# A change to a kernel

A Trainium2 kernel in Tile. Each change is traced through the code before it is run; then its result is given, and at the end why.

## The inputs

From the reference program:

~~~python
kernel_name = 'mk_decoder_preln_d1_seqx_r4_9d57a5'
~~~

The reference program's inputs, by name, type and shape:

~~~text
x: float32 [8, 256, 1024]
ctx_4096: float32 [8, 256, 1024]
L0_attn_Win: float32 [128, 1024]
L0_attn_bin: float32 [128]
L0_attn_ln1_w: float32 [4, 128]
L0_attn_ln1_b: float32 [4, 128]
L0_attn_phz_re: float32 [4, 128]
L0_attn_phz_im: float32 [4, 128]
L0_attn_lc_re: float32 [4, 128]
L0_attn_lc_im: float32 [4, 128]
L0_attn_sc_lin: float32 [4, 128]
L0_attn_ln2_w: float32 [4, 128]
L0_attn_ln2_b: float32 [4, 128]
L0_attn_W1: float32 [4, 512, 128]
L0_attn_b1: float32 [4, 512]
L0_attn_W2: float32 [4, 128, 512]
L0_attn_b2: float32 [4, 128]
L0_attn_lnl_w: float32 [128]
L0_attn_lnl_b: float32 [128]
L0_attn_Wout: float32 [1024, 128]
L0_attn_bout: float32 [1024]
L0_xattn_conv_w: float32 [1, 2, 7]
L0_xattn_bn_gamma: float32 [1]
L0_xattn_bn_beta: float32 [1]
L0_ffn_gate_w: float32 [1024, 8]
L0_ffn_expert_w: float32 [8, 1024, 1024]
~~~

## The kernel

This version passes the check below. Parts that the changes do not touch are left out, as marked.

~~~python
import itertools
from contextlib import ExitStack
import concourse.bass as bass
import concourse.tile as tile
from concourse import mybir
from concourse.masks import make_identity
from concourse._compat import with_exitstack
F32 = mybir.dt.float32
U8 = mybir.dt.uint8
I32 = mybir.dt.int32
AF = mybir.ActivationFunctionType
ALU = mybir.AluOpType
AX = mybir.AxisListType
P = 128
B, S, D = 8, 256, 1024
NT = B * S // P
DEPTH, DIM, DFF = 4, 128, 512
NK = D // P
NCH = 4
CT = 512
E = 8
EPS = 1e-5
TOPC = 154
DROP = S - TOPC
TILES = 4
MORE = B * S // P - TILES
LISTED = 26
ALWAYS = 4
BRANCHES = 8
FAR = 1 << 20
SENT = -3.4028234663852886e38
TINY = 1e-30
TAPS = 7
PARTS = 4
GH = B * NK // PARTS
TRIALS = 5
SHARE = -0.2563
REACH = 0.6
SLOPE = 84.0
_COLS = {}
_at = 0
for _name, _n in (
    ("bin", 1), ("ln1_w", DEPTH), ("ln1_b", DEPTH), ("phz_re", DEPTH), ("phz_im", DEPTH),
    ("lc_re", DEPTH), ("lc_im", DEPTH), ("sc_lin", DEPTH), ("ln2_w", DEPTH), ("ln2_b", DEPTH),
    ("b1", DEPTH * 4), ("b2", DEPTH), ("lnl_w", 1), ("lnl_b", 1),
    ("conv_w", 2 * TAPS), ("bn_gamma", 1), ("bn_beta", 1),
):
    _COLS[_name] = (_at, _n)
    _at += _n
NVEC = _at
@with_exitstack
def decoder_kernel(ctx: ExitStack, tc: tile.TileContext, x_t, x_rows, ctx_t, vecs, win_t, w1_t, w2_t, wout_t,
                   bout, gate_w, expert_w, out):
    nc = tc.nc
    const = ctx.enter_context(tc.tile_pool(name="const", bufs=1))
    until_routed = ctx.enter_context(ExitStack())
    xpool = until_routed.enter_context(tc.tile_pool(name="x", bufs=1, side="right"))
    maskp = ctx.enter_context(tc.tile_pool(name="mask", bufs=1))
    statp = ctx.enter_context(tc.tile_pool(name="stats", bufs=1))
    until_gates = ctx.enter_context(ExitStack())
    psum = until_gates.enter_context(tc.tile_pool(name="psum", bufs=2, space=bass.MemoryType.PSUM))
    tp_bufs, mm_bufs, st_bufs = 2, 3, 2
    def ps_tp():
        return psum.tile([P, CT], F32, tag="tp", name="ps_tp", bufs=tp_bufs)
    def ps_mm():
        return psum.tile([P, CT], F32, tag="mm", name="ps_mm", bufs=mm_bufs)
    def ps_st():
        return psum.tile([P, CT], F32, tag="st", name="ps_st", bufs=st_bufs)
    psum_cols = until_gates.enter_context(tc.tile_pool(name="psum_cols", bufs=1, space=bass.MemoryType.PSUM))
    shared = psum_cols.tile([P, 16, 32], F32, name="ps_cols")
    places = itertools.cycle(range(16))
    def ps_cols():
        return shared[:, next(places), :]
    ident = const.tile([P, P], F32, name="ident")
    make_identity(nc, ident)
    ones = const.tile([P, P], F32, name="ones")
    nc.gpsimd.memset(ones, 1.0)
    mean_x = const.tile([P, P], F32, name="mean_x")
    nc.gpsimd.memset(mean_x, 1.0 / D)
    mean_w = const.tile([P, 1], F32, name="mean_w")
    nc.gpsimd.memset(mean_w, 1.0 / DIM)
    root = const.tile([P, NT // NCH], F32, name="minus_half")
    nc.gpsimd.memset(root, -0.5)
    center = const.tile([P, P], F32, name="center")
    nc.vector.tensor_scalar(center, ident, 1.0 / DIM, None, ALU.subtract)
    eps_t = const.tile([P, 1], F32, name="eps_t")
    nc.gpsimd.memset(eps_t, EPS)
    upper = const.tile([P, P], F32, name="upper")
    nc.gpsimd.memset(upper, 1.0)
    nc.gpsimd.affine_select(out=upper, in_=upper, pattern=[[1, P]], compare_op=ALU.is_gt, fill=0.0,
                            base=0, channel_multiplier=-1)
    def numbered(name, pattern, n, base=0, step=1, pool=const):
        i = pool.tile([P, n], I32, name=f"{name}_i")
        nc.gpsimd.iota(i, pattern=pattern, base=base, channel_multiplier=step)
        f = pool.tile([P, n], F32, name=name)
        nc.gpsimd.tensor_copy(f, i)
        return f
    token = numbered("token", [[P, NT]], NT)
    ebase = numbered("ebase", [[TILES * P, E]], E, step=0)
    ejump = numbered("ejump", [[(MORE - TILES) * P, E]], E, base=(E - 1) * TILES * P, step=0)
    dram = ctx.enter_context(tc.tile_pool(name="dram", bufs=1, space=bass.MemoryType.DRAM))
    SLOTS = E * (TILES + MORE) * P
    meta = dram.tile([SLOTS + P, 2], F32, name="meta")
    normed_rows = dram.tile([B * S + P, D], F32, name="normed_rows")
    vec = const.tile([P, NVEC], F32, name="vec")
    nc.scalar.dma_start(out=vec, in_=vecs)
    gw = const.tile([P, NK, E], F32, name="gw")
    nc.scalar.dma_start(out=gw, in_=gate_w)
    bo = const.tile([P, NK], F32, name="bo")
    nc.scalar.dma_start(out=bo, in_=bout)
    def col(name, i=0):
        at, n = _COLS[name]
        return vec[:, at + i : at + i + 1]
    def cols(name):
        at, n = _COLS[name]
        return vec[:, at : at + n]
    xs = [xpool.tile([P, NK, CT], F32, tag=f"x{c}", name=f"x{c}") for c in range(NCH)]
    mean_of = const.tile([P, NT], F32, name="mean_of")
    inv_std = const.tile([P, NT], F32, name="inv_std")
    def over_features(rs):
        rb = ps_st()
        for q in range(4):
            nc.tensor.transpose(rb[:, q * P : (q + 1) * P], rs[:, q : q + 1].to_broadcast([P, P]), ident)
        return rb
    def after(ins, others, reason):
        for o in others:
            tc.add_manual_dep(ins, o.name, mybir.DependencyInfo(
                mybir.DependencyClass.Sync, mybir.DependencyReason.DATA), reason=reason)
    with ExitStack() as early:
        tkp = early.enter_context(tc.tile_pool(name="topk", bufs=1))
        v = nc.vector
        fails = tkp.tile([P, PARTS], F32, name="fails", bufs=1)
        place = tkp.tile([P, 8], F32, name="place", bufs=1)
        for r in range(8):
            nc.gpsimd.memset(place[:, r : r + 1], float(r + 1))
        power = tkp.tile([P, GH], F32, name="power", bufs=1)
        nc.gpsimd.memset(power, 0.5)
        def signs(n):
            return float(S - 2 * n)
        def load_ctx(hb):
            ctx_h = tkp.tile([P, GH, S], F32, tag="ctx", name="ctx", bufs=2)
            for q in range(GH // 4):
                b, g = divmod(hb * (GH // 4) + q, 2)
                nc.sync.dma_start(out=ctx_h[:, 4 * q : 4 * q + 4, :].rearrange("p j c -> p (j c)"),
                                  in_=ctx_t[b, g])
            return ctx_h
        ctxs = []
        def search(hb):
            ctx_h = ctxs[hb] if hb < len(ctxs) else load_ctx(hb)
            def small(name, n=1, dt=F32):
                shape = [P, GH] if n == 1 else [P, GH, n]
                return tkp.tile(shape, dt, tag=f"tk_{name}", name=f"tk_{name}", bufs=2)
            def pair(name, dt=F32):
                return tkp.tile([P, 2, GH], dt, tag=f"tk_{name}", name=f"tk_{name}", bufs=2)
            st = small("st", 6)
            for i in range(GH):
                v.bn_stats(st[:, i, :], ctx_h[:, i, :])
            sd = small("sd")
            v.tensor_scalar(sd, st[:, :, 2], 2.0 / S, TINY, ALU.mult, ALU.add)
            nc.gpsimd.tensor_tensor(sd, sd, power, ALU.pow)
            trial = pair("trial")
            ends = tkp.tile([P, 2, 2, GH], F32, tag="tk_ends", name="tk_ends", bufs=2)
            v.scalar_tensor_tensor(trial[:, 0], sd, -SHARE, st[:, :, 1], ALU.mult, ALU.subtract)
            v.scalar_tensor_tensor(ends[:, 0, 0], sd, REACH, trial[:, 0], ALU.mult, ALU.add)
            v.scalar_tensor_tensor(ends[:, 0, 1], sd, -REACH, trial[:, 0], ALU.mult, ALU.add)
# ... lines 166 to 168 left out
            for n in range(TRIALS - 1):
                for i in range(GH):
                    junk = tkp.tile([P, S], F32, tag="tkj", name="tkj")
# ... lines 172 to 175 left out
                v.tensor_scalar(is_high, trial[:, 1], signs(DROP), None, ALU.is_le)
                for side, which in enumerate((is_low, is_high)):
                    v.copy_predicated(ends[:, :, side], which.unsqueeze(1).to_broadcast([P, 2, GH]),
                                      trial)
                aim = DROP + (3.5 if n == TRIALS - 2 else 2.5)
                wide, r, w = pair("wide"), small("r"), small("w")
                v.tensor_tensor(wide, ends[:, :, 1], ends[:, :, 0], ALU.subtract)
# ... lines 183 to 190 left out
            for i in range(GH):
                hid = tkp.tile([P, S], F32, tag="hid", name="hid")
# ... lines 193 to 214 left out
            for i in range(GH):
                b, j = divmod(hb * GH + i, NK)
                v.tensor_scalar(mask[:, b, j, :], ctx_h[:, i, :], t[:, i : i + 1], None, ALU.is_ge)
            yield
        waiting = [search(hb) for hb in range(PARTS)]
# ... lines 220 to 234 left out
        smax = statp.tile([P, 2, B, NK], F32, name="smax")
        ssum = statp.tile([P, 2, B, NK], F32, name="ssum")
        def kept_and_dropped(c):
            for u in range(2):
                b = 2 * c + u
                for k in range(NK):
                    src = xs[c][:, k, u * S : (u + 1) * S]
                    comb = statp.tile([P, 2, S], F32, tag="comb", name="comb", bufs=3)
                    for st, (x0, x1, op) in enumerate(((src, mask[:, b, k, :], ALU.mult),
                                                       (src, comb[:, 0, :], ALU.subtract))):
                        nc.vector.tensor_tensor_reduce(comb[:, st, :], x0, x1, 1.0, SENT, op, ALU.max,
                                                       accum_out=smax[:, st, b, k : k + 1])
# ... lines 247 to 249 left out
        def normed_x1(c):
            rb = over_features(inv_std[:, 4 * c : 4 * c + 4])
            for g in range(2):
                o = slice(4 * g, 4 * g + 4)
                nc.vector.tensor_tensor(xs[c][:, o, :], xs[c][:, o, :],
                                        rb.unsqueeze(1).to_broadcast([P, 4, CT]), ALU.mult)
        with ExitStack() as dec:
            wp = dec.enter_context(tc.tile_pool(name="wdec", bufs=1))
            w1 = wp.tile([P, DEPTH, DFF], F32, name="w1")
            w2 = wp.tile([P, DEPTH, DFF // P, DIM], F32, name="w2")
            win = wp.tile([P, NK, DIM], F32, tag="w_io", name="win")
            b1 = wp.tile([P, DEPTH * 4], F32, name="b1f")
            b2 = wp.tile([P, DEPTH], F32, name="b2f")
            turned_w = wp.tile([P, DEPTH, DIM], F32, name="turned_w")
            h = [wp.tile([P, CT], F32, tag=f"h{c}", name=f"h{c}") for c in range(NCH)]
            turn = wp.tile([P, DEPTH, 2, S], F32, name="turn")
            decay = wp.tile([P, DEPTH], F32, name="decay")
            init_a = wp.tile([P, DEPTH], F32, name="init_a")
            init_b = wp.tile([P, DEPTH], F32, name="init_b")
            lp = dec.enter_context(tc.tile_pool(name="lay", bufs=2))
            def line_tile(name):
                return lp.tile([P, CT], F32, tag="y", name=name, bufs=4)
            def columns_std(cols, out_):
                ve = lp.tile([P, 4], F32, tag="ve", name="ve", bufs=4)
                nc.vector.tensor_scalar(ve, cols[:, 0:4], EPS, None, ALU.add)
                nc.gpsimd.tensor_tensor(out_, ve, root, ALU.pow)
            def wide_inverse_std(src, out_):
                acc = None
                for g in range(NK // 2):
                    sq = lp.tile([P, 2, CT], F32, tag="sq", name="sq")
                    nc.scalar.activation(sq, src[:, 2 * g : 2 * g + 2, :], AF.Square)
                    if acc is not None:
                        nc.gpsimd.tensor_tensor(sq, sq, acc, ALU.add)
# ... lines 283 to 290 left out
            def load_x(c):
                for g in range(2):
                    o = slice(4 * g, 4 * g + 4)
                    nc.sync.dma_start(out=xs[c][:, o, :], in_=x_t[c, :, o, :])
            rows = []
            def load_rows(c):
                r = maskp.tile([P, CT // P, D], F32, tag="mask", name="rows")
                nc.sync.dma_start(out=r, in_=x_rows[c])
                mv = lp.tile([P, 4, 2], F32, tag="mv", name="mv")
                for q in range(4):
                    st = lp.tile([P, 2, 6], F32, tag="bn", name="bn", bufs=2)
# ... lines 302 to 305 left out
                ve = lp.tile([P, 4], F32, tag="ve", name="ve", bufs=4)
                nc.vector.tensor_scalar(ve, mv[:, :, 1], EPS, None, ALU.add)
                rs = lp.tile([P, 4], F32, tag="rs0", name="rs0", bufs=4)
                nc.gpsimd.tensor_tensor(rs, ve, root, ALU.pow)
                rows.append(rs)
            load_rows(0)
            load_x(0)
# ... lines 313 to 322 left out
            mask = maskp.tile([P, B, NK, S], U8, tag="mask", name="mask")
            v = nc.vector
            def small(name):
                return wp.tile([P, DEPTH], F32, tag=f"tab_{name}", name=name)
            powers = []
            def phases(some):
# ... lines 329 to 332 left out
                for m, (pc, ps) in enumerate(powers):
                    n = 1 << m
                    lo, hi = slice(0, n), slice(n, 2 * n)
                    tmp = lp.tile([P, 2, 2, S], F32, tag="mi", name="tab_tmp")
# ... lines 337 to 410 left out
            off = wp.tile([P, NK], F32, name="off")
# ... lines 412 to 418 left out
            omm = lp.tile([P, CT], F32, tag="z", name="omm")
# ... lines 420 to 423 left out
            bin_c = wp.tile([P, 1], F32, name="bin_c")
            v.tensor_copy(bin_c, bp[:, 0:1])
            def start(c):
                hps = ps_tp()
                for k in range(NK):
                    nc.tensor.matmul(out=hps, lhsT=win[:, k, :], rhs=xs[c][:, k, :],
                                     start=(k == 0), stop=(k == NK - 1))
                rb = over_features(rows[c])
                rbs = lp.tile([P, CT], F32, tag="z", name="rbs")
                nc.scalar.copy(rbs, rb)
                v.tensor_tensor(h[c], hps, rbs, ALU.mult)
                nc.scalar.activation(h[c], h[c], AF.Identity, bias=bin_c)
            start(0)
            advance(2)
            t16 = wp.tile([P, 16], F32, name="t16")
# ... lines 439 to 455 left out
            def inverse_std(src):
                sq = line_tile("sq1")
                nc.scalar.activation(sq, src, AF.Square)
                st = ps_cols()
                for q in range(4):
                    nc.tensor.matmul(out=st[:, q : q + 1], lhsT=sq[:, q * P : (q + 1) * P], rhs=mean_w,
                                     start=True, stop=True)
                rs = lp.tile([P, 4], F32, tag="rs", name="rs", bufs=4)
                columns_std(st, rs)
                return over_features(rs)
            def both(v, dims):
                return v.unsqueeze(dims).to_broadcast([P, 2, 2, S])
            def recurrence(l, c):
                rb = inverse_std(h[c])
# ... lines 470 to 473 left out
                mi = lp.tile([P, 2, 2, S], F32, tag="mi", name="mi", bufs=2)
# ... lines 475 to 480 left out
                nc.vector.tensor_tensor(mi, mi, both(turn[:, l], 2), ALU.mult)
                return mi
            def second_norm(l, c, mi):
                xc = ps_mm()
# ... lines 485 to 492 left out
                z = lp.tile([P, CT], F32, tag="z", name="z")
                nc.vector.tensor_tensor(z, xc, rbs, ALU.mult)
                return xc, z
            def feedforward(l, c, xc, z):
                fs = []
                for f in range(DFF // P):
# ... lines 499 to 501 left out
                    ft = lp.tile([P, CT], F32, tag="f", name="f", bufs=4)
# ... lines 503 to 508 left out
            def put_out(c):
                at_c = slice(4 * c, 4 * c + 4)
                rb = inverse_std(h[c])
                z = lp.tile([P, CT], F32, tag="z", name="z")
# ... lines 513 to 528 left out
            def weights_out():
                wo = wp.tile([P, NK, DIM], F32, tag="w_io", name="wo")
# ... lines 531 to 536 left out
                wo_mean = wp.tile([P, 1], F32, name="wo_mean")
# ... lines 538 to 543 left out
                bo_mean = wp.tile([P, 1], F32, name="bo_mean")
                v.tensor_reduce(bo_mean, bp[:, 0:NK], AX.X, ALU.add)
                v.tensor_scalar(bo, bo, bo_mean, None, ALU.subtract)
                for g in range(2):
# ... lines 548 to 551 left out
                    off = lp.tile([P, CT], F32, tag="z", name="off")
                    v.tensor_scalar(off, om, 1.0 / DIM, 1.0 / DIM, ALU.mult, ALU.add)
                    v.tensor_tensor(wo[:, o, :].rearrange("p k d -> p (k d)"),
                                    wo[:, o, :].rearrange("p k d -> p (k d)"), off, ALU.subtract)
                return wo, wo_mean, bo_mean
            cells = [(l, c) for l in range(DEPTH) for c in range(NCH)]
            last = len(cells) - NCH
# ... lines 559 to 579 left out
        bad = tkp.tile([P, 1], F32, name="bad", bufs=1)
# ... lines 581 to 583 left out
        any_ = tkp.tile([1, 1], I32, name="any", bufs=1)
        v.tensor_copy(any_, bp[0:1, 0:1])
        wrong = nc.values_load(any_[0:1, 0:1], min_val=0, max_val=P)
    with tc.If(wrong != 0):
        with tc.tile_pool(name="slow", bufs=2) as tkp:
            for b in range(B):
                for g in range(2):
                    raw = tkp.tile([P, 4, S], F32, tag="raw", name="raw", bufs=1)
                    nc.sync.dma_start(out=raw.rearrange("p j c -> p (j c)"), in_=ctx_t[b, g])
                    t = tkp.tile([P, 4, S], F32, tag="tk", name="tk")
                    nc.scalar.mul(t, raw[:, :, ::-1], -1.0)
                    for j in range(4):
                        w = t[:, j, :]
                        left = DROP
                        while left > 0:
                            m8 = tkp.tile([P, 8], F32, tag="m8", name="m8", bufs=4)
# ... lines 600 to 603 left out
                            left -= 8
                    nc.vector.tensor_scalar(mask[:, b, 4 * g : 4 * g + 4, :], t[:, :, ::-1], SENT,
                                            None, ALU.is_gt)
        for c in range(NCH):
            kept_and_dropped(c)
    ep = ctx.enter_context(tc.tile_pool(name="route", bufs=2))
    ROWS = SLOTS // P + 1
    vacant_i = ep.tile([P, ROWS], I32, name="vacant_i", bufs=1)
    nc.gpsimd.iota(vacant_i, pattern=[[1, ROWS]], base=0, channel_multiplier=1)
    vacant = ep.tile([P, ROWS, 2], F32, name="vacant", bufs=1)
    nc.gpsimd.memset(vacant, 0.0)
    nc.gpsimd.tensor_copy(vacant[:, :, 0], vacant_i)
    past = ep.tile([P, ROWS], F32, name="past", bufs=1)
# ... lines 617 to 621 left out
    zero = ep.tile([P, D // 4], F32, name="zero", bufs=1)
# ... lines 623 to 628 left out
    gwm = ep.tile([P, E], F32, name="gwm", bufs=1)
    nc.vector.tensor_copy(gwm, mp[:, 0:E])
    gwc = ep.tile([P, NK, E], F32, name="gwc", bufs=1)
    nc.vector.tensor_tensor(gwc, gw, gwm.unsqueeze(1).to_broadcast([P, NK, E]), ALU.subtract)
    std = ep.tile([P, NT], F32, name="std", bufs=1)
    nc.vector.reciprocal(std, inv_std)
    until_sorted = ExitStack()
    with tc.tile_pool(name="xattn", bufs=2) as cp:
        NC = B * NK
# ... lines 638 to 640 left out
        for base, edge in ((1, 0), (-1, 7)):
            m = cp.tile([P, P], F32, tag=f"sh{edge}", name=f"sh{edge}", bufs=1)
            nc.gpsimd.memset(m, 0.0)
            if base == 1:
                nc.gpsimd.tensor_copy(m[:, 1:P], ident[:, 0 : P - 1])
            else:
                nc.gpsimd.tensor_copy(m[:, 0 : P - 1], ident[:, 1:P])
            nc.gpsimd.memset(m.rearrange("p (g e) -> p g e", e=NK)[:, :, edge : edge + 1], 0.0)
            sh.append(m)
        HALO = TAPS // 2
        lines = []
        for src in (smax, ssum):
            tp = ps_tp()
            nc.tensor.transpose(tp[:, 0:P], src.rearrange("p s b j -> p (s b j)"), ident)
            r = cp.tile([P, P + 2 * HALO], F32, tag="row", name="row")
            nc.vector.tensor_copy(r[:, HALO : HALO + P], tp[:, 0:P])
# ... lines 657 to 665 left out
        z = cp.tile([P, P], F32, name="zc", bufs=1)
        for ch in range(2):
            for k in range(TAPS):
                w = col("conv_w", ch * TAPS + k)
                if ch == 0 and k == 0:
                    nc.vector.tensor_scalar(z, lines[0][:, 0:P], w, None, ALU.mult)
                else:
                    nc.vector.scalar_tensor_tensor(z, lines[ch][:, k : k + P], w, z, ALU.mult, ALU.add)
        half = cp.tile([P, P], F32, name="half", bufs=1)
# ... lines 675 to 678 left out
        def stream_mean(src):
            one = cp.tile([P, 1], F32, tag="one", name="one")
            nc.vector.tensor_reduce(one, src, AX.X, ALU.add)
            mp = ps_st()
            nc.tensor.matmul(out=mp[:, 0:1], lhsT=half, rhs=one, start=True, stop=True)
            got = cp.tile([P, 1], F32, tag="got", name="got")
            nc.vector.tensor_copy(got, mp[:, 0:1])
            return got
        nc.vector.tensor_scalar(z, z, stream_mean(z), None, ALU.subtract)
        zq = cp.tile([P, P], F32, name="zq", bufs=1)
        nc.vector.tensor_tensor(zq, z, z, ALU.mult)
        sd = cp.tile([P, 1], F32, name="bn_sd", bufs=1)
        nc.scalar.activation(sd, stream_mean(zq), AF.Sqrt, bias=eps_t)
        rsd = cp.tile([P, 1], F32, name="bn_rs", bufs=1)
# ... lines 693 to 695 left out
        ga = cp.tile([P, P], F32, name="ga", bufs=1)
# ... lines 697 to 699 left out
        gT = cp.tile([P, 2, B, NK], F32, name="gT", bufs=1)
        nc.vector.tensor_copy(gT.rearrange("p s b j -> p (s b j)"), tp[:, 0:P])
        gd = cp.tile([P, B, NK], F32, name="gd", bufs=1)
        nc.vector.tensor_tensor(gd, gT[:, 0], gT[:, 1], ALU.subtract)
        lg = ep.tile([P, NT, 2 * E], F32, name="lg", bufs=1)
        nc.gpsimd.memset(lg, SENT)
        pay = ep.tile([P, 2, NT, 2], F32, name="pay", bufs=1)
        for m in range(2):
            nc.vector.tensor_copy(pay[:, m, :, 0], token)
        count = ep.tile([P, E], F32, name="count", bufs=1)
        TC = NT // NCH
        def grid(name, bufs=2):
            return ep.tile([P, TC, E], F32, tag=name, name=name, bufs=bufs)
        def over_experts(v):
            return v.unsqueeze(2).to_broadcast([P, TC, E])
        scatters = []
        def route(c, before):
            at_c = slice(TC * c, TC * c + TC)
            mv = ep.tile([P, TC, 2], F32, tag="ts_mv", name="ts_mv")
# ... lines 719 to 723 left out
            lline = ep.tile([E, CT], F32, tag="lline", name="lline")
            nc.scalar.copy(lline, lrow[0:E, :])
            lt = ps_st()
            for q in range(TC):
# ... lines 728 to 730 left out
                pt = psum.tile([P, 2, CT], F32, tag="x2", name="ps_x2")
                for k in range(NK):
                    nc.tensor.transpose(pt[:, k // 4, (k % 4) * P : (k % 4 + 1) * P], xs[c][:, k, o], ident)
                row = ep.tile([P, D], F32, tag="row", name="row", bufs=8)
                tiles.append(row)
                st = ep.tile([P, 2, 6], F32, tag="ts_st", name="ts_st", bufs=4)
                for g in range(2):
                    nc.scalar.activation(row[:, g * CT : (g + 1) * CT], pt[:, g, :], AF.Identity,
                                         bias=mean_of[:, i : i + 1])
                    nc.vector.bn_stats(st[:, g, :], row[:, g * CT : (g + 1) * CT])
                nc.vector.bn_aggr(mv[:, q, :], st)
                nc.scalar.dma_start(out=out[i * P : (i + 1) * P, :], in_=row)
            rs = ep.tile([P, TC], F32, tag="ts_rs", name="ts_rs")
            nc.vector.tensor_scalar(rs, mv[:, :, 1], EPS, None, ALU.add)
            nc.gpsimd.tensor_tensor(rs, rs, root, ALU.pow)
            nm = ep.tile([P, TC], F32, tag="ts_nm", name="ts_nm")
            nc.vector.scalar_tensor_tensor(nm, mv[:, :, 0], -1.0, rs, ALU.mult, ALU.mult)
            nc.vector.tensor_tensor(lg[:, at_c, 0:E], lt[:, 0 : TC * E].rearrange("p (q e) -> p q e", q=TC),
                                    over_experts(rs), ALU.mult)
            for q, row in enumerate(tiles):
                i = TC * c + q
                xn = ep.tile([P, D], F32, tag="normed", name="normed", bufs=2)
                nc.scalar.activation(xn, row, AF.Identity, bias=nm[:, q : q + 1], scale=rs[:, q : q + 1])
                nc.sync.dma_start(out=normed_rows[i * P : (i + 1) * P, :], in_=xn)
            m8 = ep.tile([P, TC, 8], F32, tag="top8", name="top8")
            left = ep.tile([P, TC, 2 * E], F32, tag="leftover", name="leftover")
            df, wt, sel = grid("df"), grid("wt"), grid("sel")
            for q in range(TC):
                nc.vector.max(m8[:, q, :], lg[:, TC * c + q, 0:E])
            nc.vector.tensor_tensor(df, lg[:, at_c, 0:E], m8[:, :, 0:1].to_broadcast([P, TC, E]),
                                    ALU.subtract)
            nc.scalar.activation(df, df, AF.Exp)
            nc.vector.memset(m8[:, :, 2:8], SENT)
            for q in range(TC):
                nc.vector.match_replace(left[:, q, :], m8[:, q, :], lg[:, TC * c + q, :], SENT)
            nc.vector.tensor_scalar(sel, left[:, :, 0:E], SENT, None, ALU.is_le)
            nc.vector.tensor_tensor(wt, sel, df, ALU.mult)
            tot = ep.tile([P, TC], F32, tag="tot", name="tot")
            nc.vector.tensor_reduce(tot, wt, AX.X, ALU.add)
            nc.vector.reciprocal(tot, tot)
            nc.vector.tensor_tensor(wt, wt, over_experts(tot), ALU.mult)
            rank = ps_st()
            for q in range(TC):
                o = slice(q * E, (q + 1) * E)
                first = before is None
                nc.tensor.matmul(out=rank[:, o], lhsT=upper, rhs=sel[:, q, :], start=True, stop=first)
                if not first:
                    nc.tensor.matmul(out=rank[:, o], lhsT=ones, rhs=before, start=False, stop=True)
                upto = ep.tile([P, E], F32, tag="upto", name="upto", bufs=6)
                if first:
                    nc.vector.tensor_copy(upto, sel[:, q, :])
                else:
                    nc.vector.tensor_tensor(upto, before, sel[:, q, :], ALU.add)
                before = upto
            rank = rank[:, 0 : TC * E].rearrange("p (q e) -> p q e", q=TC)
            slot, key = grid("slot"), grid("key")
            by_e = ebase.unsqueeze(1).to_broadcast([P, TC, E])
            nc.vector.scalar_tensor_tensor(slot, rank, float(TILES * P),
                                           ejump.unsqueeze(1).to_broadcast([P, TC, E]), ALU.is_ge, ALU.mult)
            nc.vector.tensor_tensor(slot, slot, rank, ALU.add)
            nc.vector.tensor_tensor(slot, slot, by_e, ALU.add)
            nc.vector.tensor_scalar(key, sel, -float(FAR), float(FAR), ALU.mult, ALU.add)
            nc.vector.tensor_tensor(key, key, by_e, ALU.add)
            low = ep.tile([P, TC], F32, tag="low", name="low")
            nc.vector.tensor_reduce(low, key, AX.X, ALU.min)
            isa, isb = grid("isa"), grid("isb")
            nc.vector.tensor_tensor(isa, key, over_experts(low), ALU.is_equal)
            nc.vector.tensor_tensor(isb, sel, isa, ALU.subtract)
            places = []
            for m, (which, what) in enumerate(((isa, slot), (isb, slot), (isa, wt), (isb, wt))):
                prod = grid("prod")
                nc.vector.tensor_tensor(prod, which, what, ALU.mult)
                got = ep.tile([P, TC], F32, tag=f"got{m}", name=f"got{m}")
                nc.vector.tensor_reduce(got, prod, AX.X, ALU.add)
                if m < 2:
                    at = ep.tile([P, TC], I32, tag=f"at{m}", name=f"at{m}", bufs=NCH)
                    nc.vector.tensor_copy(at, got)
                    places.append(at)
                else:
                    nc.vector.tensor_copy(pay[:, m - 2, at_c, 1], got)
            for q in range(TC):
                for m, at in enumerate(places):
                    move = nc.gpsimd.indirect_dma_start(
                        out=meta, out_offset=bass.IndirectOffsetOnAxis(ap=at[:, q : q + 1], axis=0),
                        in_=pay[:, m, TC * c + q, :], in_offset=None, bounds_check=SLOTS - 1,
                        oob_is_err=False).ins
                    for other in scatters:
                        tc.declare_no_dep(move, other, reason="distinct slots")
                    after(move, empty, "vacant first")
                    scatters.append(move)
            return before
        until_gates.close()
        st_bufs = 4
        psum = until_sorted.enter_context(tc.tile_pool(name="psum_rows", bufs=2, space=bass.MemoryType.PSUM))
        def gated(c):
            sb = over_features(std[:, TC * c : TC * c + TC])
            for u in range(2):
                b = 2 * c + u
                for g in range(2):
                    gate = cp.tile([P, 4, S], F32, tag="gate", name="gate", bufs=4)
                    for j in range(4):
                        k = 4 * g + j
                        nc.scalar.activation(gate[:, j, :], mask[:, b, k, :], AF.Identity,
                                             bias=gT[:, 1, b, k : k + 1], scale=gd[:, b, k : k + 1])
                    o = slice(u * S, (u + 1) * S)
                    nc.vector.tensor_tensor(gate, gate, sb[:, o].unsqueeze(1).to_broadcast([P, 4, S]), ALU.add)
                    x2 = xs[c][:, 4 * g : 4 * g + 4, o]
                    nc.vector.tensor_tensor(x2, x2, gate, ALU.mult)
        before = None
        gated(0)
        for c in range(NCH):
            if c + 1 < NCH:
                gated(c + 1)
            before = route(c, before)
        total = ps_st()
        nc.tensor.matmul(out=total[:, 0:E], lhsT=ones, rhs=before, start=True, stop=True)
        nc.vector.tensor_copy(count, total[:, 0:E])
    until_routed.close()
    until_sorted.close()
    tp_bufs, mm_bufs, st_bufs = 2, 4, 2
    psum = ctx.enter_context(tc.tile_pool(name="psum_exp", bufs=2, space=bass.MemoryType.PSUM))
    wpool = ctx.enter_context(tc.tile_pool(name="wexp", bufs=5))
    KH = NK // 2
    sp_ = ctx.enter_context(tc.tile_pool(name="slots", bufs=2))
    tb = ctx.enter_context(tc.tile_pool(name="list", bufs=1))
    def load_weights(e):
        ws = []
        for g in range(2):
            for kh in range(2):
                w = wpool.tile([P, KH, CT], F32, tag="w", name="w")
                nc.sync.dma_start(
                    out=w,
                    in_=expert_w[e, kh * KH * P : (kh + 1) * KH * P, g * CT : (g + 1) * CT].rearrange(
                        "(k p) o -> p k o", p=P))
                ws.append(w)
        return [[ws[2 * g + k // KH][:, k % KH, :] for g in range(2)] for k in range(NK)]
    def gather_weights(rows):
        ws = []
        for k in range(NK):
            if k % 2 == 0:
                w = wpool.tile([P, 2, D], F32, tag="w", name="w")
            nc.gpsimd.indirect_dma_start(
                out=w[:, k % 2, :], out_offset=None, in_=expert_w.rearrange("e k o -> (e k) o"),
                in_offset=bass.IndirectOffsetOnAxis(ap=rows[:, k : k + 1], axis=0),
                bounds_check=E * D - 1)
            ws.append([w[:, k % 2, g * CT : (g + 1) * CT] for g in range(2)])
        return ws
    def gathered(token):
        src = sp_.tile([P, D], F32, tag="src", name="src", bufs=4)
        nc.gpsimd.indirect_dma_start(
            out=src, out_offset=None, in_=normed_rows,
            in_offset=bass.IndirectOffsetOnAxis(ap=token, axis=0), bounds_check=B * S + P - 1)
        return src
    def apply(ws, src, token, weight):
        xT = sp_.tile([P, D], F32, tag="xT", name="xT", bufs=3)
        for g in range(2):
            tp = ps_tp()
            for k in range(4):
                kk = 4 * g + k
                nc.tensor.transpose(tp[:, k * P : (k + 1) * P], src[:, kk * P : (kk + 1) * P], ident)
            if g == 0:
                nc.scalar.copy(xT[:, 0:CT], tp)
            else:
                nc.vector.tensor_copy(xT[:, CT:D], tp)
        y = sp_.tile([P, D], F32, tag="y", name="y", bufs=3)
        for g in range(2):
            op = ps_mm()
            for k in range(NK):
                nc.tensor.matmul(out=op, lhsT=xT[:, k * P : (k + 1) * P], rhs=ws[k][g], start=(k == 0),
                                 stop=(k == NK - 1))
            o = slice(g * CT, (g + 1) * CT)
            if g == 0:
                nc.scalar.mul(y[:, o], op, weight)
            else:
                nc.vector.tensor_scalar(y[:, o], op, weight, None, ALU.mult)
        nc.gpsimd.indirect_dma_start(
            out=out, out_offset=bass.IndirectOffsetOnAxis(ap=token, axis=0),
            in_=y, in_offset=None, bounds_check=B * S + P - 1, compute_op=ALU.add)
    FIRST = E * TILES
    filled = ep.tile([FIRST, P, 2], F32, name="filled", bufs=1)
    fetch = nc.sync.dma_start(out=filled, in_=meta[0 : FIRST * P].rearrange("(j p) w -> j p w", p=P)).ins
    after(fetch, scatters, "slots filled")
    to = ep.tile([P, FIRST], I32, name="to", bufs=1)
    wgt = ep.tile([P, FIRST], F32, name="wgt", bufs=1)
    for m, what in enumerate((to, wgt)):
        tp = ps_st()
        nc.tensor.transpose(tp[:, 0:FIRST], filled[:, :, m], ident[0:FIRST, 0:FIRST])
        nc.vector.tensor_copy(what, tp[:, 0:FIRST])
    AHEAD = 3
    jobs = [(to[:, j : j + 1], wgt[:, j : j + 1]) for j in range(FIRST)]
    srcs = [gathered(jobs[j][0]) for j in range(AHEAD)]
    expert = numbered("expert", [[1, E], [0, MORE]], E * MORE, step=0, pool=tb)
    further = numbered("further", [[1, E * MORE]], E * MORE, base=-MORE * E, step=0, pool=tb)
    limit = numbered("limit", [[P, MORE]], MORE, base=TILES * P, step=0, pool=tb)
    listed = numbered("listed", [[1, LISTED]], LISTED, base=1, step=0, pool=tb)
    lane = numbered("lane", [[0, LISTED]], LISTED, pool=tb)
    feature = numbered("feature", [[0, LISTED], [P, NK]], LISTED * NK, pool=tb)
    v = nc.vector
    M = E * MORE
    some = tb.tile([P, E, MORE], F32, name="some")
    v.tensor_tensor(some, count.unsqueeze(2).to_broadcast([P, E, MORE]),
                    limit.unsqueeze(1).to_broadcast([P, E, MORE]), ALU.is_gt)
    some = some.rearrange("p e i -> p (e i)")
    number = tb.tile([P, M], F32, name="number")
    v.tensor_tensor_scan(number, ones[:, 0:1].to_broadcast([P, M]), some, 0.0, ALU.mult, ALU.add)
    length = tb.tile([P, 1], I32, name="length")
    v.tensor_copy(length, number[:, M - 1 : M])
    found = tb.tile([P, 2, LISTED], F32, name="found")
    for m, what in enumerate((further, expert)):
        held = tb.tile([P, M], F32, name=f"held{m}")
        v.tensor_tensor(held, some, what, ALU.mult)
        hit = tb.tile([P, LISTED, M], F32, tag="hit", name="hit")
        v.tensor_tensor(hit, number.unsqueeze(1).to_broadcast([P, LISTED, M]),
                        listed.unsqueeze(2).to_broadcast([P, LISTED, M]), ALU.is_equal)
        v.tensor_tensor(hit, hit, held.unsqueeze(1).to_broadcast([P, LISTED, M]), ALU.mult)
        v.tensor_reduce(found[:, m, :], hit, AX.X, ALU.add)
    at = tb.tile([P, LISTED], F32, name="at")
    v.scalar_tensor_tensor(at, found[:, 0, :], float(P), lane, ALU.mult, ALU.add)
    v.tensor_scalar(at, at, float(SLOTS), None, ALU.add)
    slots = tb.tile([P, LISTED], I32, name="slots")
    v.tensor_copy(slots, at)
    rowf = tb.tile([P, LISTED, NK], F32, name="rowf")
    v.scalar_tensor_tensor(rowf, found[:, 1, :].unsqueeze(2).to_broadcast([P, LISTED, NK]), float(D),
                           feature.rearrange("p (j k) -> p j k", k=NK), ALU.mult, ALU.add)
    rows = tb.tile([P, LISTED, NK], I32, name="rows")
    v.tensor_copy(rows, rowf)
    def tokens_of(slot):
        got = tb.tile([P, 2], F32, tag="got", name="got", bufs=2)
        read = nc.gpsimd.indirect_dma_start(
            out=got, out_offset=None, in_=meta, in_offset=bass.IndirectOffsetOnAxis(ap=slot, axis=0),
            bounds_check=SLOTS + P - 1).ins
        after(read, scatters, "slots filled")
        token = tb.tile([P, 1], I32, tag="token", name="token_x", bufs=ALWAYS + 2)
        v.tensor_copy(token, got[:, 0:1])
        weight = tb.tile([P, 1], F32, tag="weight", name="weight_x", bufs=ALWAYS + 2)
        v.tensor_copy(weight, got[:, 1:2])
        return token, weight
    order = []
    for e in range(E):
        order += [(e, j) for j in range(e * TILES, (e + 1) * TILES)]
        m = e - (E - 1 - ALWAYS)
        if 0 <= m < ALWAYS:
            order.append((E + m, FIRST + m))
    for m in range(ALWAYS):
        jobs.append(tokens_of(slots[:, m : m + 1]))
    ws, holds = None, None
    for n, (e, j) in enumerate(order):
        if holds != e:
            ws = load_weights(e) if e < E else gather_weights(rows[:, e - E, :])
            holds = e
        if n + AHEAD < len(order):
            srcs.append(gathered(jobs[order[n + AHEAD][1]][0]))
        apply(ws, srcs[n], *jobs[j])
    def further_tile(slot, row):
        token, weight = tokens_of(slot)
        ws = gather_weights(row)
        apply(ws, gathered(token), token, weight)
    n = nc.values_load(length[0:1, 0:1], min_val=0, max_val=LISTED)
    with ExitStack() as nest:
        for m in range(ALWAYS, BRANCHES):
            nest.enter_context(tc.If(n > m))
            further_tile(slots[:, m : m + 1], rows[:, m, :])
        nest.enter_context(tc.If(n > BRANCHES))
        with tc.For_i(BRANCHES, LISTED) as m:
            slot = tb.tile([P, 1], I32, tag="slot1", name="slot1")
            v.tensor_copy(slot, slots[:, bass.ds(m, 1)])
            row = tb.tile([P, NK], I32, tag="row1", name="row1")
            v.tensor_copy(row, rows[:, bass.ds(m, 1), :].rearrange("p a k -> p (a k)"))
            further_tile(slot, row)
def _laid_out(i):
    import numpy as np
    i = {k: np.asarray(v) for k, v in i.items()}
    a = {k[len("L0_attn_"):]: v for k, v in i.items() if k.startswith("L0_attn_")}
    vec = np.empty((P, NVEC), np.float32)
    def put(name, value):
        at, n = _COLS[name]
        vec[:, at : at + n] = value
    for name in ("ln1_w", "ln1_b", "phz_re", "phz_im", "lc_re", "lc_im", "sc_lin", "ln2_w", "ln2_b",
                 "b2"):
        put(name, a[name].T)
    for name in ("bin", "lnl_w", "lnl_b"):
        put(name, a[name][:, None])
    put("b1", a["b1"].reshape(DEPTH * 4, P).T)
    put("conv_w", i["L0_xattn_conv_w"].reshape(1, -1))
    put("bn_gamma", i["L0_xattn_bn_gamma"].reshape(1, 1))
    put("bn_beta", i["L0_xattn_bn_beta"].reshape(1, 1))
    ctx_t = i["ctx_4096"].reshape(B, S, 2, 4, P).transpose(0, 2, 4, 3, 1)
    return {
        "x_t": i["x"].reshape(NCH, CT, NK, P).transpose(0, 3, 2, 1),
        "x_rows": i["x"].reshape(NCH, CT // P, P, D).transpose(0, 2, 1, 3),
        "ctx_t": ctx_t.reshape(B, 2, P, 4 * S),
        "vecs": vec,
        "win_t": a["Win"].T.reshape(NK, P, DIM).transpose(1, 0, 2),
        "w1_t": a["W1"].transpose(2, 0, 1),
        "w2_t": a["W2"].reshape(DEPTH, DIM, DFF // P, P).transpose(3, 0, 2, 1),
        "wout_t": a["Wout"].T,
        "bout": a["bout"].reshape(NK, P).T,
        "gate_w": i["L0_ffn_gate_w"].reshape(NK, P, E).transpose(1, 0, 2),
        "expert_w": i["L0_ffn_expert_w"],
    }
def kernel(**inputs):
    import numpy as _np
    import concourse.bacc as _bacc
    import concourse.tile as _tile
    from concourse import mybir as _mybir
    from concourse.bass_utils import run_bass_kernel_spmd as _run
    nc = _bacc.Bacc("TRN2", target_bir_lowering=False, num_devices=1)
    arrays, args = {}, []
    for name, a in _laid_out(inputs).items():
        a = _np.ascontiguousarray(a)
        arrays[f"in_{name}_dram"] = a
        args.append(nc.dram_tensor(f"in_{name}_dram", a.shape, _mybir.dt.from_np(a.dtype), kind="ExternalInput").ap())
    args.append(nc.dram_tensor("out_0_dram", (B * S + P, D), F32, kind="ExternalOutput").ap())
    with _tile.TileContext(nc) as tc:
        decoder_kernel(tc, *args)
    r = _run(nc, [arrays], core_ids=[0])
    return r.results[0]["out_0_dram"][: B * S].reshape(B, S, D)
~~~

## The check

Each version is built for the chip and then run in the instruction-level simulator with its race detector on. The run must end, and the outputs must be finite and agree with the reference within bounds. A version can fail by a data race, a semaphore race, a deadlock, NaN or inf, wrong values, a read of memory that it has not written, or a refusal by the build. The simulator fills memory that was never written with NaN and refuses most reads of bytes that still belong to an earlier tile. Tile gives a tile its slot at its first write; tiles of one tag take their slots in the order in which the code first writes them, while other ready work may be reordered; a deadlock over slots is found when the kernel is built.

## Change 1, to the kernel above

~~~diff
--- before.py
+++ after.py
@@ -55,8 +55,8 @@
     const = ctx.enter_context(tc.tile_pool(name="const", bufs=1))
     until_routed = ctx.enter_context(ExitStack())
     xpool = until_routed.enter_context(tc.tile_pool(name="x", bufs=1, side="right"))
-    maskp = ctx.enter_context(tc.tile_pool(name="mask", bufs=1))
-    statp = ctx.enter_context(tc.tile_pool(name="stats", bufs=1))
+    maskp = until_routed.enter_context(tc.tile_pool(name="mask", bufs=1, side="right"))
+    statp = until_routed.enter_context(tc.tile_pool(name="stats", bufs=1, side="right"))
     until_gates = ctx.enter_context(ExitStack())
     psum = until_gates.enter_context(tc.tile_pool(name="psum", bufs=2, space=bass.MemoryType.PSUM))
     tp_bufs, mm_bufs, st_bufs = 2, 3, 2
@@ -864,19 +864,19 @@
                         "(k p) o -> p k o", p=P))
                 ws.append(w)
         return [[ws[2 * g + k // KH][:, k % KH, :] for g in range(2)] for k in range(NK)]
-    def gather_weights(rows):
+    def gather_weights(rows, tag="w", bufs=None):
         ws = []
         for k in range(NK):
             if k % 2 == 0:
-                w = wpool.tile([P, 2, D], F32, tag="w", name="w")
+                w = wpool.tile([P, 2, D], F32, tag=tag, name="w", bufs=bufs)
             nc.gpsimd.indirect_dma_start(
                 out=w[:, k % 2, :], out_offset=None, in_=expert_w.rearrange("e k o -> (e k) o"),
                 in_offset=bass.IndirectOffsetOnAxis(ap=rows[:, k : k + 1], axis=0),
                 bounds_check=E * D - 1)
             ws.append([w[:, k % 2, g * CT : (g + 1) * CT] for g in range(2)])
         return ws
-    def gathered(token):
-        src = sp_.tile([P, D], F32, tag="src", name="src", bufs=4)
+    def gathered(token, tag="src", bufs=4):
+        src = sp_.tile([P, D], F32, tag=tag, name="src", bufs=bufs)
         nc.gpsimd.indirect_dma_start(
             out=src, out_offset=None, in_=normed_rows,
             in_offset=bass.IndirectOffsetOnAxis(ap=token, axis=0), bounds_check=B * S + P - 1)
@@ -981,22 +981,23 @@
         if n + AHEAD < len(order):
             srcs.append(gathered(jobs[order[n + AHEAD][1]][0]))
         apply(ws, srcs[n], *jobs[j])
-    def further_tile(slot, row):
+    def fetched(slot, row, tags=(("w", None), ("src", 4))):
         token, weight = tokens_of(slot)
-        ws = gather_weights(row)
-        apply(ws, gathered(token), token, weight)
+        ws = gather_weights(row, *tags[0])
+        return ws, gathered(token, *tags[1]), token, weight
+    ready = fetched(slots[:, ALWAYS : ALWAYS + 1], rows[:, ALWAYS, :], (("w_next", 4), ("src_next", 1)))
     n = nc.values_load(length[0:1, 0:1], min_val=0, max_val=LISTED)
     with ExitStack() as nest:
         for m in range(ALWAYS, BRANCHES):
             nest.enter_context(tc.If(n > m))
-            further_tile(slots[:, m : m + 1], rows[:, m, :])
+            apply(*(ready if m == ALWAYS else fetched(slots[:, m : m + 1], rows[:, m, :])))
         nest.enter_context(tc.If(n > BRANCHES))
         with tc.For_i(BRANCHES, LISTED) as m:
             slot = tb.tile([P, 1], I32, tag="slot1", name="slot1")
             v.tensor_copy(slot, slots[:, bass.ds(m, 1)])
             row = tb.tile([P, NK], I32, tag="row1", name="row1")
             v.tensor_copy(row, rows[:, bass.ds(m, 1), :].rearrange("p a k -> p (a k)"))
-            further_tile(slot, row)
+            apply(*fetched(slot, row))
 def _laid_out(i):
     import numpy as np
     i = {k: np.asarray(v) for k, v in i.items()}
~~~

### Trace

1. The diff, hunk by hunk.
 - `maskp` and `statp` leave `ctx` for `until_routed` and go to `side="right"` (SBUF tags `mask`, `comb`, `smax`, `ssum`).
 - `gather_weights` gains `tag="w", bufs=None`; tiles are [P, 2, 1024] F32.
 - `gathered` gains `tag="src", bufs=4`; tiles are [P, 1024] F32.
 - `further_tile` becomes `fetched`, which returns `ws, src, token, weight`.
 - `ready = fetched(...)` for index 4 runs before `values_load` and before the Ifs, with tags `w_next` (4) and `src_next` (1).
 - The branch for m=4 applies `ready`; branches 5 to 7 and the loop apply `fetched(...)`.

2. Pool nesting. On the right the order is x, mask, stats, all entered through `until_routed`. `until_routed.close()` leaves them as stats, mask, x, which is the reverse of opening. The pools opened between (`topk`, `wdec`, `lay`, `slow`, `route`, `xattn`) name no side, so they stand on the other side, and `xattn` has left its `with` before the close. PSUM and DRAM pools are separate memories. The order of the stacks holds.

3. Is a mask or stats tile read after the close? Printed uses of `mask` are the `is_ge` writes in `search`, the slow branch, `kept_and_dropped` and `gated`. The last `gated(3)` is issued at c=2 in the loop, before the close. `smax` and `ssum` are read in `for src in (smax, ssum)`, also before. `comb` belongs to `kept_and_dropped`. After the close the code uses `count`, `to`, `wgt`, `ones` and `ident`, which come from `ep` and `const`. No late reader is printed.

4. The freed bytes go to later pools. `wexp`, `slots` and `list` can land where mask or x stood. Among their first writes are DMAs such as `load_weights(0)` and `gathered`. Tile records the accesses and releases of the old tiles and makes the new first write wait, just as `x` was released at this same call. The freed mask is last read by ScalarE in `gated`, an access that Tile sees as an ordinary operand.

5. Space in the last phase, per partition.
 - `wexp`: 5 × 8192 = 40960, plus `w_next` 4 × 8192 = 32768, giving 73728.
 - `slots`: src 16384, xT 12288, y 12288, `src_next` 4096, giving 45056.
 - `list`: `hit` 9984, the numbered pairs about 3700, the rest about 4000, near 18000.
 - `route`: row 32768, normed 8192, lline 4096, the rest about 10200, near 55300.
 - `const`: near 3650.
 The sum is about 196000 bytes. The Trainium skill's SBUF page gives about 208 KiB usable, 212992 bytes. Some 17000 bytes remain, so the margin is not a close one. Mask (16384) and stats (at least 7168) no longer count here. In the earlier phases the same pools coexist and the total is the same, only split otherwise between the sides.

6. Signature and unpacking. `gather_weights(row, *tags[0])` receives `"w", None` or `"w_next", 4`. `gathered(token, *tags[1])` receives `"src", 4` or `"src_next", 1`. `bufs=None` stands for the pool's number, 5, if the builder treats None as absent; most calls in the kernel leave the argument out and are served by such a default. The main loop's `gather_weights(rows[:, e - E, :])` takes the same defaults. `apply(*(ws, src, token, weight))` matches `apply(ws, src, token, weight)`.

7. Slots of `w_next`. k=0, 2, 4, 6 create four tiles; each is filled by two gathers, into `w[:, 0, :]` and `w[:, 1, :]`. Four buffers hold all four, with no fifth request. `src_next` is requested once. Neither ring wraps, so no gather waits on a reader inside the If. Had `ready` used tag `w`, its tiles would have shared the five slots with the branches; here they do not.

8. Rings of `tokens_of`. `token` and `weight` have ALWAYS + 2 = 6 slots. Jobs 0 to 3 take slots 0 to 3, `ready` slot 4, m=5 slot 5, m=6 slot 0, m=7 slot 1, the loop body slot 2. Slot 0 is last read by the apply of order entry (8, 32), which precedes in code. Slot 4, held by `ready`, is not taken again before its apply. `got` (2 slots) is copied out by `tensor_copy` at once. This is also the order in which the old code created them.

9. What does `ready` read when the list has four entries or fewer? `number` never equals 5, so `hit` sums to 0 and `found` is 0. Then `at = 0*P + lane + SLOTS`, rows SLOTS to SLOTS+127 of `meta`, within `bounds_check=SLOTS + P - 1` and within its SLOTS + P rows. `ROWS = SLOTS // P + 1` = 129 covers them in `vacant`; the DMA that stores them is among the left-out lines. Jobs 0 to 3 go to those same rows whenever the list is shorter than 4. `rows` becomes `feature`, 0 to 1023, inside `expert_w`. The token fetched there indexes `normed_rows`, whose P tail rows must be written by lines not printed; unlisted jobs gather them as well. Its result is never applied when n ≤ 4.

10. And when n ≥ 5? `found` for listed 5 yields a `further` between -96 and -1, hence a slot in 32·128 to 127·128 plus lane, filled by scatters. `after(read, scatters, "slots filled")` is inside `tokens_of`, so the hoisted read keeps its edges. The gather of `normed_rows` follows the sync stores through tensor tracking. `expert_w` is an input.

11. Does hoisting cross any write? `apply` writes only `out`, `xT` and `y`; `ready` reads `meta`, `normed_rows` and `expert_w`. No overlap. The accumulate into `out` stays in `apply`, in the branch. The DMA page warns that an accumulate beside another access of the same bytes loses data; the order between accumulates through `out` is unchanged, because Tile tracks that tensor.

12. Tiles written outside and read inside the If. TensorE reads `w_next` and `src_next` in the branch; the wait for the gathers' completion is emitted at that use. If the branch is skipped, the kernel's closing drain covers them and no reader exists. The back edge of `For_i` is reached only in the taken nest, where `apply(ready)` has already consumed the gathers.

13. Operand legality. The gathers are GpSimd-issued DMAs into SBUF, and matmul rhs slices are 512 columns of F32, so each output in `ps_mm()` stays within one bank. All start at partition 0.

14. Weighing. The riskiest new access is the unconditional gather for index 4 when the list is short; `bounds_check=SLOTS + P - 1` and the 129 rows of `vacant` close it, apart from the unprinted store. Next is the use of released mask memory, closed by Tile's releases and by `gated(3)` preceding the close. A small doubt stays on `bufs=None`. The forecast is a pass.

Verdict before the run: it passes the check (chance of passing: 88 in 100).

### Result

The version passed the check. It also gave the right result on a Trainium2 chip.

## Why change 1 passed

A near version deadlocked:

~~~text
DeadlockException: Deadlock detected!
Tile w_9589 (needed by I-9580, BassTileConditionalBlock from kernel.py::990) is waiting for a slot of tag 'w' (without tag= or offset=, a tile's tag is its name) of pool 'wexp' (bufs=8); only 4 of that tag's slots are held (by w_9496, w_9503, w_9510, w_9517), but this control-flow block can't start until as many are free as its body uses.
If the tiles on a line above must be live at the same time, raise bufs= for their tag or give some of them another tag.
  line 1045, in kernel: with _tile.TileContext(nc) as tc:
~~~

From that version to this one (the hunks that bear on the fault; one other is left out):

~~~diff
--- before.py
+++ after.py
@@ -850,5 +850,5 @@
     tp_bufs, mm_bufs, st_bufs = 2, 4, 2
     psum = ctx.enter_context(tc.tile_pool(name="psum_exp", bufs=2, space=bass.MemoryType.PSUM))
-    wpool = ctx.enter_context(tc.tile_pool(name="wexp", bufs=8))
+    wpool = ctx.enter_context(tc.tile_pool(name="wexp", bufs=5))
     KH = NK // 2
     sp_ = ctx.enter_context(tc.tile_pool(name="slots", bufs=2))
@@ -865,9 +865,9 @@
                 ws.append(w)
         return [[ws[2 * g + k // KH][:, k % KH, :] for g in range(2)] for k in range(NK)]
-    def gather_weights(rows):
+    def gather_weights(rows, tag="w", bufs=None):
         ws = []
         for k in range(NK):
             if k % 2 == 0:
-                w = wpool.tile([P, 2, D], F32, tag="w", name="w")
+                w = wpool.tile([P, 2, D], F32, tag=tag, name="w", bufs=bufs)
             nc.gpsimd.indirect_dma_start(
                 out=w[:, k % 2, :], out_offset=None, in_=expert_w.rearrange("e k o -> (e k) o"),
@@ -876,6 +876,6 @@
             ws.append([w[:, k % 2, g * CT : (g + 1) * CT] for g in range(2)])
         return ws
-    def gathered(token):
-        src = sp_.tile([P, D], F32, tag="src", name="src", bufs=4)
+    def gathered(token, tag="src", bufs=4):
+        src = sp_.tile([P, D], F32, tag=tag, name="src", bufs=bufs)
         nc.gpsimd.indirect_dma_start(
             out=src, out_offset=None, in_=normed_rows,
@@ -982,9 +982,9 @@
             srcs.append(gathered(jobs[order[n + AHEAD][1]][0]))
         apply(ws, srcs[n], *jobs[j])
-    def fetched(slot, row):
+    def fetched(slot, row, tags=(("w", None), ("src", 4))):
         token, weight = tokens_of(slot)
-        ws = gather_weights(row)
-        return ws, gathered(token), token, weight
-    ready = fetched(slots[:, ALWAYS : ALWAYS + 1], rows[:, ALWAYS, :])
+        ws = gather_weights(row, *tags[0])
+        return ws, gathered(token, *tags[1]), token, weight
+    ready = fetched(slots[:, ALWAYS : ALWAYS + 1], rows[:, ALWAYS, :], (("w_next", 4), ("src_next", 1)))
     n = nc.values_load(length[0:1, 0:1], min_val=0, max_val=LISTED)
     with ExitStack() as nest:
~~~

The place most likely to break is the entry to the nested `tc.If(n > m)` for m=5. The prefetched tiles of `ready` are written before the outer `tc.If` and last read inside it, so they stay held while the nested block waits to start. The message gives the rule: a control-flow block cannot start until as many slots of a tag are free as its body uses.

In the near version `ready` called `gather_weights(row)` under tag `w` with `bufs=8`. Its four tiles (likely w_9496, w_9503, w_9510, w_9517) left four free. The body asks for 16: four each for m=5, 6, 7 and the loop. More than four were therefore wanted, and the holders were not released before the nested block could start.

Here `(("w_next", 4), ("src_next", 1))` moves the held tiles to other tags, so all five `w` slots can be free at entry. Since 16 exceeds 5, the demand is likely capped at the ring's size. `src` needed the same: the body uses four of four slots, and one held would leave three. `token` and `weight` keep their tags: one of six is held and the body uses four, so five free suffice.

The trace in hindsight. The forecast was right, and step 7 came nearest to deciding it: separate rings for `w_next` and `src_next`. It asked only whether a gather waits on a reader, never whether the block can start with slots held; the message's rule is missing. Step 8 likewise counts the token ring in turn, not at block entry.

Step 11 is false at "`apply` writes only `out`, `xT` and `y`": it also writes PSUM through `ps_tp()` and `ps_mm()`. No harm follows, since `ready` uses no PSUM.

Step 9 overstates at "Jobs 0 to 3 go to those same rows whenever the list is shorter than 4": only the jobs past the end of the list do, since a listed number still finds its own slot. The bounds it gives still hold.

Steps 9 (the vacant store and the tail rows of `normed_rows`) and 3 rested partly on left-out lines. Step 6 guessed at `bufs=None` and step 12 at the closing drain. The pass settles that `bufs=None` builds and that the space fits.

To carry over. When a prefetch is hoisted above a `tc.If` and consumed inside it, ahead of a nested block, count for each tag the slots still held at the nested block's entry against those its whole body uses, further nested blocks and loop included, and at most the tag's `bufs`; a tag whose remaining slots fall short of that needs, for instance, a separate tag for the held tiles or more buffers.
